# Double buffering of the graph-projection staging rows XGS between the ScalarE evacuation and the store to xg_dram

A Trainium2 kernel in raw Bass, reviewed for correctness before it was run.

## The reference

~~~python
import numpy as np
import jax
import jax.numpy as jnp
def _softmax(x, axis=-1):
    return jax.nn.softmax(x, axis=axis)
def _gelu(x):
    return jax.nn.gelu(x, approximate=True)
def _silu(x):
    return jax.nn.silu(x)
def _sigmoid(x):
    return jax.nn.sigmoid(x)
def _layernorm(x, axis=-1, eps=1e-05):
    m = jnp.mean(x, axis=axis, keepdims=True)
    v = jnp.var(x, axis=axis, keepdims=True)
    return (x - m) / jnp.sqrt(v + eps)
def _scatter_add(tgt, idx, src, axis=0):
    return tgt.at[idx].add(src)
def _segment_sum(src, seg, n):
    return jax.ops.segment_sum(src, seg, n)
kernel_name = 'mk_gps_d1_gnn_r32_65b0d6'
def setup_inputs(seed: int=0):
    np.random.seed(seed)
    _w = jnp.asarray
    def _rec_inputs():
        import jax
        import jax.numpy as jnp
        _gk = jax.random.key(seed)
        x = -0.0002117 + 1 * jax.random.normal(jax.random.fold_in(_gk, 1), (3125, 256), jnp.float32)
        _s = jax.random.randint(jax.random.fold_in(_gk, 2), (25000,), 0, 3125, jnp.int32)
        _d = jax.random.randint(jax.random.fold_in(_gk, 3), (25000,), 0, 3125, jnp.int32)
        _loop = jnp.arange(3125, dtype=jnp.int32)
        src = jnp.concatenate([_s, _d, _loop])
        dst = jnp.concatenate([_d, _s, _loop])
        _o = jnp.argsort(dst, stable=True)
        src = src[_o]
        dst = dst[_o]
        edge_weight = jax.random.uniform(jax.random.fold_in(_gk, 12), (53125,), jnp.float32, 0.0, 1)
        return (x, src, dst, edge_weight)
    x, src, dst, edge_weight = _rec_inputs()
    def _L0_gnn_setup():
        import jax, jax.numpy as jnp
        import numpy as np
        N_NODES = 3125
        N_EDGES = 100000
        D_IN = 256
        D_OUT = 256
        key = jax.random.key(seed)
        k1, k2, k3, k4, k5 = jax.random.split(key, 5)
        X = jax.random.normal(k1, (N_NODES, D_IN), dtype=jnp.float32)
        edge_row = jax.random.randint(k2, (N_EDGES,), 0, N_NODES, dtype=jnp.int32)
        edge_col = jax.random.randint(k3, (N_EDGES,), 0, N_NODES, dtype=jnp.int32)
        edge_val = jax.random.uniform(k4, (N_EDGES,), dtype=jnp.float32)
        W = jax.random.normal(k5, (D_OUT, D_IN), dtype=jnp.float32) * (6.0 / (D_IN + D_OUT)) ** 0.5
        b = jnp.zeros((D_OUT,), dtype=jnp.float32)
        return {'X': X, 'edge_row': edge_row, 'edge_col': edge_col, 'edge_val': edge_val, 'W': W, 'b': b}
    _L0_gnn_all = _L0_gnn_setup()
    _L0_gnn_in = {k: v for k, v in _L0_gnn_all.items() if k in ('W', 'b')}
    del _L0_gnn_all
    def _L0_mix_setup():
        import jax, jax.numpy as jnp
        import numpy as np
        N, F, C, H = (32, 128, 256, 8)
        D = C // H
        EPS_ATTN = 1e-06
        EPS_LN = 1e-05
        def layer_norm(x, g, b):
            mu = jnp.mean(x, axis=-1, keepdims=True)
            var = jnp.var(x, axis=-1, keepdims=True)
            return (x - mu) * jax.lax.rsqrt(var + EPS_LN) * g + b
        key = jax.random.key(seed)
        ks = jax.random.split(key, 8)
        s = 1.0 / np.sqrt(C)
        return {'x': jax.random.normal(ks[0], (N, F, C), jnp.float32), 'Wqkv': jax.random.uniform(ks[1], (3 * C, C), jnp.float32, -s, s), 'ln1_g': jnp.ones((C,), jnp.float32), 'ln1_b': jnp.zeros((C,), jnp.float32), 'W1': jax.random.uniform(ks[2], (C, C), jnp.float32, -s, s), 'b1': jax.random.uniform(ks[3], (C,), jnp.float32, -s, s), 'W2': jax.random.uniform(ks[4], (C, C), jnp.float32, -s, s), 'b2': jax.random.uniform(ks[5], (C,), jnp.float32, -s, s), 'ln2_g': jnp.ones((C,), jnp.float32), 'ln2_b': jnp.zeros((C,), jnp.float32)}
    _L0_mix_all = _L0_mix_setup()
    _L0_mix_in = {k: v for k, v in _L0_mix_all.items() if k in ('Wqkv', 'ln1_g', 'ln1_b', 'W1', 'b1', 'W2', 'b2', 'ln2_g', 'ln2_b')}
    del _L0_mix_all
    def _L0_ffn_setup():
        import math
        import jax, jax.numpy as jnp
        import numpy as np
        CAPACITY_FACTOR = 1.25
        TOP_K = 2
        LN_EPS = 1e-05
        def _layer_norm(x, gamma, beta):
            mu = jnp.mean(x, axis=-1, keepdims=True)
            var = jnp.var(x, axis=-1, keepdims=True)
            return (x - mu) * jax.lax.rsqrt(var + LN_EPS) * gamma + beta
        key = jax.random.key(seed)
        ks = jax.random.split(key, 4)
        B, S, D, F, E = (8, 128, 256, 512, 8)
        x = jax.random.normal(ks[0], (B, S, D), dtype=jnp.float32)
        Wr = jax.random.normal(ks[1], (D, E), dtype=jnp.float32) / np.sqrt(D)
        br = jnp.zeros((E,), jnp.float32)
        W1 = jax.random.normal(ks[2], (E, D, F), dtype=jnp.float32) / np.sqrt(D)
        b1 = jnp.zeros((E, F), jnp.float32)
        W2 = jax.random.normal(ks[3], (E, F, D), dtype=jnp.float32) / np.sqrt(F)
        b2 = jnp.zeros((E, D), jnp.float32)
        gamma = jnp.ones((D,), jnp.float32)
        beta = jnp.zeros((D,), jnp.float32)
        return {'x': x, 'Wr': Wr, 'br': br, 'W1': W1, 'b1': b1, 'W2': W2, 'b2': b2, 'gamma': gamma, 'beta': beta}
    _L0_ffn_all = _L0_ffn_setup()
    _L0_ffn_in = {k: v for k, v in _L0_ffn_all.items() if k in ('Wr', 'br', 'W1', 'b1', 'W2', 'b2', 'gamma', 'beta')}
    del _L0_ffn_all
    return {'x': x, 'src': src, 'dst': dst, 'edge_weight': edge_weight, 'L0_gnn_W': _L0_gnn_in['W'], 'L0_gnn_b': _L0_gnn_in['b'], 'L0_mix_Wqkv': _L0_mix_in['Wqkv'], 'L0_mix_ln1_g': _L0_mix_in['ln1_g'], 'L0_mix_ln1_b': _L0_mix_in['ln1_b'], 'L0_mix_W1': _L0_mix_in['W1'], 'L0_mix_b1': _L0_mix_in['b1'], 'L0_mix_W2': _L0_mix_in['W2'], 'L0_mix_b2': _L0_mix_in['b2'], 'L0_mix_ln2_g': _L0_mix_in['ln2_g'], 'L0_mix_ln2_b': _L0_mix_in['ln2_b'], 'L0_ffn_Wr': _L0_ffn_in['Wr'], 'L0_ffn_br': _L0_ffn_in['br'], 'L0_ffn_W1': _L0_ffn_in['W1'], 'L0_ffn_b1': _L0_ffn_in['b1'], 'L0_ffn_W2': _L0_ffn_in['W2'], 'L0_ffn_b2': _L0_ffn_in['b2'], 'L0_ffn_gamma': _L0_ffn_in['gamma'], 'L0_ffn_beta': _L0_ffn_in['beta']}
def reference(x, src, dst, edge_weight, L0_gnn_W, L0_gnn_b, L0_mix_Wqkv, L0_mix_ln1_g, L0_mix_ln1_b, L0_mix_W1, L0_mix_b1, L0_mix_W2, L0_mix_b2, L0_mix_ln2_g, L0_mix_ln2_b, L0_ffn_Wr, L0_ffn_br, L0_ffn_W1, L0_ffn_b1, L0_ffn_W2, L0_ffn_b2, L0_ffn_gamma, L0_ffn_beta):
    import jax
    import jax.numpy as jnp
    def _L0_gnn_ref(X, edge_row, edge_col, edge_val, W, b):
        import jax, jax.numpy as jnp
        import numpy as np
        N_NODES = 3125
        N_EDGES = 100000
        D_IN = 256
        D_OUT = 256
        msgs = edge_val[:, None] * X[edge_col]
        h = jax.ops.segment_sum(msgs, edge_row, num_segments=N_NODES)
        return h @ W.T + b
    def _L0_mix_ref(x, Wqkv, ln1_g, ln1_b, W1, b1, W2, b2, ln2_g, ln2_b):
        import jax, jax.numpy as jnp
        import numpy as np
        N, F, C, H = (32, 128, 256, 8)
        D = C // H
        EPS_ATTN = 1e-06
        EPS_LN = 1e-05
        def layer_norm(x, g, b):
            mu = jnp.mean(x, axis=-1, keepdims=True)
            var = jnp.var(x, axis=-1, keepdims=True)
            return (x - mu) * jax.lax.rsqrt(var + EPS_LN) * g + b
        n, f, c = x.shape
        qkv = jnp.einsum('nfc,oc->nfo', x, Wqkv)
        q, k, v = jnp.split(qkv, 3, axis=-1)
        q = q.reshape(n, f, H, D)
        k = k.reshape(n, f, H, D)
        v = v.reshape(n, f, H, D)
        q = jax.nn.elu(q) + 1.0
        k = jax.nn.elu(k) + 1.0
        kv = jnp.einsum('nshd,nshm->nhmd', k, v)
        ksum = jnp.sum(k, axis=1)
        z = 1.0 / (jnp.einsum('nlhd,nhd->nlh', q, ksum) + EPS_ATTN)
        t = jnp.einsum('nlhd,nhmd,nlh->nlhm', q, kv, z)
        t = t.reshape(n, f, c)
        x1 = layer_norm(t + x, ln1_g, ln1_b)
        h = jax.nn.gelu(jnp.einsum('nfc,oc->nfo', x1, W1) + b1, approximate=False)
        y = jnp.einsum('nfc,oc->nfo', h, W2) + b2
        return layer_norm(y + x1, ln2_g, ln2_b)
    def _L0_ffn_ref(x, Wr, br, W1, b1, W2, b2, gamma, beta):
        import math
        import jax, jax.numpy as jnp
        import numpy as np
        CAPACITY_FACTOR = 1.25
        TOP_K = 2
        LN_EPS = 1e-05
        def _layer_norm(x, gamma, beta):
            mu = jnp.mean(x, axis=-1, keepdims=True)
            var = jnp.var(x, axis=-1, keepdims=True)
            return (x - mu) * jax.lax.rsqrt(var + LN_EPS) * gamma + beta
        B, S, D = x.shape
        E = Wr.shape[1]
        N = B * S
        K = TOP_K
        logits = jnp.mean(x, axis=1) @ Wr + br
        routing_weights = jax.nn.softmax(logits, axis=-1)
        capacity = float(math.ceil(N * CAPACITY_FACTOR / E))
        expected_loads = routing_weights.sum(axis=0) * (N / B)
        scale = jnp.where(expected_loads > capacity, capacity / expected_loads, 1.0)
        routing_weights = jax.nn.softmax(routing_weights * scale, axis=-1)
        rw_tok = jnp.broadcast_to(routing_weights[:, None, :], (B, S, E)).reshape(N, E)
        top_w, top_i = jax.lax.top_k(rw_tok, K)
        top_w = jax.nn.softmax(top_w, axis=-1)
        xf = x.reshape(N, D)
        h = jax.nn.gelu(jnp.einsum('nd,edf->enf', xf, W1) + b1[:, None, :], approximate=False)
        y = jnp.einsum('enf,efd->end', h, W2) + b2[:, None, :]
        w_dense = jnp.zeros((N, E), x.dtype).at[jnp.arange(N)[:, None], top_i].add(top_w)
        out = jnp.einsum('ne,end->nd', w_dense, y).reshape(B, S, D)
        out = _layer_norm(out + x, gamma, beta)
        return out
    xn = _layernorm(x, axis=-1)
    x = x + _L0_gnn_ref(xn, src, dst, edge_weight, L0_gnn_W, L0_gnn_b) + _L0_mix_ref(xn[None], L0_mix_Wqkv, L0_mix_ln1_g, L0_mix_ln1_b, L0_mix_W1, L0_mix_b1, L0_mix_W2, L0_mix_b2, L0_mix_ln2_g, L0_mix_ln2_b)[0]
    x = x + _L0_ffn_ref(_layernorm(x, axis=-1)[None], L0_ffn_Wr, L0_ffn_br, L0_ffn_W1, L0_ffn_b1, L0_ffn_W2, L0_ffn_b2, L0_ffn_gamma, L0_ffn_beta)[0]
    return x
_drawn_inputs = setup_inputs
def setup_inputs(seed=0):
    import zlib
    import numpy as np
    out = dict(_drawn_inputs(seed))
    spreads = {'L0_gnn_b': (0.0, 0.362),
     'L0_mix_ln1_g': (1.0, 0.2),
     'L0_mix_ln1_b': (0.0, 0.374),
     'L0_mix_ln2_g': (1.0, 0.2),
     'L0_mix_ln2_b': (0.0, 0.389),
     'L0_ffn_br': (0.0, 0.1),
     'L0_ffn_b1': (0.0, 0.8),
     'L0_ffn_b2': (0.0, 0.702),
     'L0_ffn_gamma': (1.0, 0.2),
     'L0_ffn_beta': (0.0, 0.446)}
    factors = {'L0_mix_Wqkv': 8.0, 'L0_mix_b1': 24.791, 'L0_mix_b2': 7.294, 'L0_ffn_Wr': 8.0}
    for name, (base, spread) in spreads.items():
        noise = np.random.default_rng([zlib.crc32(name.encode()), seed]).standard_normal(out[name].shape)
        drawn = base * np.exp(spread * noise) if base else spread * noise
        out[name] = jnp.asarray(drawn.astype(out[name].dtype))
    for name, factor in factors.items():
        out[name] = (out[name] * factor).astype(out[name].dtype)
    return out
~~~

## The kernel before

This version passed the check below.

Parts that the change does not touch are left out, as marked.

~~~python
import concourse.bass as bass
from concourse import mybir
from contextlib import ExitStack, contextmanager
def gps_layer_program(nc, x, row, col, weight, gnn_wT, gnn_b, qkv_wT, ln1_g, ln1_b, mix_w1T, mix_b1,
                      mix_w2T, mix_b2, ln2_g, ln2_b, router_w, router_b, exp_w1, exp_b1, exp_w2, exp_b2,
                      ffn_g, ffn_b, out, xg_dram):
    f32, bf16, i32, u32 = mybir.dt.float32, mybir.dt.bfloat16, mybir.dt.int32, mybir.dt.uint32
    f32r = mybir.dt.float32r
    ALU, ACT, AX = mybir.AluOpType, mybir.ActivationFunctionType, mybir.AxisListType
    P = 128
    N, C = out.shape
    TILES = x.shape[0] // P
    PAIRS = TILES // 2
    LAST = N - (TILES - 1) * P
    H, HD = 8, C // 8
    HH = H // 2
    CC = C // P
    EPS_ATTN, EPS_LN = 1e-6, 1e-5
    NE, FF = exp_w1.shape[0], exp_w1.shape[2]
    FJ = FF // P
    TOPK = 2
    CAPACITY = float(-(-N * 5 // (4 * NE)))
    EK = row.shape[1]
    GC = 13
    NG = EK // GC
    LC = 64
    assert NG * GC == EK and NG % 4 == 0 and TILES + GC + (TILES * (P - 1)) // P <= LC
    HAND = 6
    HANDS = 3
    RC = HANDS * HAND
    ROUNDS = 2 * PAIRS
    COLS = -(-(EK + TILES - 1) // HAND) * HAND
    TAIL = COLS // HAND - ROUNDS * HANDS
    assert TAIL == 2 and COLS <= 512
    VE = P + HH
    NH = TOPK * FJ
    BLK = 2 * P
    UPS = 4
    NBLK = N // BLK
    EARLY = PAIRS // 2
    assert NBLK == PAIRS and NBLK % 2 == 0 and NH == 8
    ctx = ExitStack()
    with ctx:
        def sb(name, shape, dt=f32):
            return scope.enter_context(nc.sbuf_tensor(name, shape, dt))
        def sem(name):
            return ctx.enter_context(nc.semaphore(name))
        scope = ctx
        X = sb("X", [P, TILES * C])
        XN = sb("XN", [P, TILES * C])
        XS = sb("XS", [P, 2, C])
        ST = sb("ST", [P, TILES * 6])
        MV = sb("MV", [P, TILES, 2])
        SD = sb("SD", [P, TILES])
        RS = sb("RS", [P, TILES])
        NM = sb("NM", [P, TILES])
        ROWC = sb("ROWC", [P, 5, C])
        B2R, L2G, L2B, FG, FB = (ROWC[:, n, :] for n in range(5))
        carrier = sb("carrier", [P, 1])
        eps_ln = sb("eps_ln", [P, 1])
        ident = sb("ident", [P, P])
        iota = sb("iota", [P, P])
        iota_c = sb("iota_c", [P, COLS])
        ones = sb("ones", [P, P])
        onesb = sb("onesb", [P, P], bf16)
        from_here = sb("from_here", [P, P], bf16)
        row0 = sb("row0", [P, P], bf16)
        zeros = sb("zeros", [P, P])
        RW = sb("RW", [P, CC, NE])
        RB = sb("RB", [1, NE])
        mhalf = sb("mhalf", [P, 1])
        scope = ctx.enter_context(ExitStack())
        until_ffn = scope
        XT = sb("XT", [P, CC, 2, P])
        XGS = sb("XGS", [P, 2, C])
        QKVW = sb("QKVW", [P, CC, 3 * C])
        GW = sb("GW", [P, CC, C])
        W1 = sb("W1", [P, CC, C])
        W2 = sb("W2", [P, CC, C])
        L1G = sb("L1G", [P, CC])
        L1B = sb("L1B", [P, CC])
        GNB = sb("GNB", [P, C])
        B1C = sb("B1C", [P, CC])
        iota_i = sb("iota_i", [P, COLS], i32)
        local_p = sb("local_p", [P, 1])
        local_i = sb("local_i", [P, 1], i32)
        hmask = sb("hmask", [P, VE])
        SW = sb("SW", [P, COLS])
        SPI = sb("SPI", [P, COLS], i32)
        SLI = sb("SLI", [P, COLS], i32)
        SLO = sb("SLO", [P, COLS])
        SIX = sb("SIX", [P, COLS], i32)
        BID = sb("BID", [1, ROUNDS + 1, -(-RC // 4) * 4], i32)
        VX = sb("VX", [P, 2, CC, VE])
        scope = ctx.enter_context(ExitStack())
        EROW = sb("EROW", [P, EK], i32)
        ECOL = sb("ECOL", [P, EK], i32)
        EW = sb("EW", [P, EK])
        EBI = sb("EBI", [P, EK], i32)
        EBF = sb("EBF", [P, EK], bf16)
        ELO = sb("ELO", [P, EK], i32)
        EPCI = sb("EPCI", [P, EK], i32)
        EPC = sb("EPC", [P, EK])
        SLOT = sb("SLOT", [P, EK])
        SLOTI = EBI
        TMPI = sb("TMPI", [P, EK], i32)
        LANE = sb("LANE", [P, EK])
        LCOL = sb("LCOL", [P, EK])
        JMAP = sb("JMAP", [P, NG])
        JPAIR = sb("JPAIR", [P, NG // 2])
        sort_scope = scope
        scope = ctx.enter_context(ExitStack())
        RESTART = sb("RESTART", [P, EK], bf16)
        OH = sb("OH", [P, TILES, EK], bf16)
        SC = sb("SC", [P, TILES, EK], bf16)
        NT = TILES * NG
        CNT = sb("CNT", [P, TILES, NG])
        Q1 = sb("Q1", [P, TILES, NG])
        Q0 = sb("Q0", [P, TILES, NG])
        RSB = sb("RSB", [P, TILES, NG])
        Q1I = sb("Q1I", [P, TILES, NG], i32)
        Q0I = sb("Q0I", [P, TILES, NG], i32)
        QLI = sb("QLI", [P, TILES, NG], i32)
        F0, F1 = Q0, Q1
        TCH = sb("TCH", [P, NG, TILES])
        LINC = sb("LINC", [P, NG, TILES])
        LOFF = sb("LOFF", [P, NG, TILES])
        RSG = sb("RSG", [P, NG, TILES])
        TAB0 = sb("TAB0", [P, NG, TILES], bf16)
        TAB1 = sb("TAB1", [P, NG, TILES], bf16)
        DC = sb("DC", [P, NG, TILES])
        DD = LINC
        NBI = sb("NBI", [P, TILES], i32)
        NBF = sb("NBF", [P, TILES])
        CBI = sb("CBI", [P, TILES])
        CB = sb("CB", [P, TILES])
        CBD = sb("CBD", [P, TILES])
        CBP = sb("CBP", [P, 1])
        CMP = sb("CMP", [P, COLS])
        PRD = sb("PRD", [P, 2, TILES, GC])
        scope.close()
        scope = sort_scope
        LH = sb("LH", [P, 4, GC, LC])
        AS = sb("AS", [P, 4, GC, P])
        OI = sb("OI", [P, 4, GC, P])
        LD = sb("LD", [P, GC, P])
        GSW = sb("GSW", [P, 2, P])
        GSP = sb("GSP", [P, 2, P])
        OJ = sb("OJ", [P, 2, COLS])
        scope.close()
        scope = until_ffn
        QT = sb("QT", [P, CC, TILES * P])
        IDXS = sb("IDXS", [P, HANDS, HAND], i32)
        RING = sb("RING", [P, RC, C])
        SEL = sb("SEL", [P, HAND, P])
        NK = sb("NK", [P, 2, C])
        EXK = sb("EXK", [P, 2, C])
        KS = sb("KS", [P, 2, C])
        NQ = sb("NQ", [P, CC, 2 * P])
        QR = sb("QR", [P, CC, 2 * P])
        KR = sb("KR", [P, 2, C])
        EQ = sb("EQ", [P, CC, 2 * P])
        KVM = sb("KVM", [P, CC, VE])
        QS = sb("QS", [P, 2, CC, P])
        DEN = sb("DEN", [P, 2, H])
        RZ = sb("RZ", [P, 2, H])
        TX = sb("TX", [P, 2, C])
        TN = sb("TN", [P, 2, C])
# ... lines 169 to 173 left out
        HS = sb("HS", [P, CC, 2, P])
        scope.close()
        scope = ctx
        QH = sb("QH", [P, CC, TILES * P], f32r)
        QL = sb("QL", [P, CC, TILES * P], f32r)
        MEANR = sb("MEANR", [1, C])
        MEAN = sb("MEAN", [P, CC])
        R = sb("R", [1, 12, NE])
        RI = sb("RI", [1, NE], u32)
        WB = sb("WB", [P, TOPK])
# ... lines 184 to 190 left out
        HF = sb("HF", [P, UPS, BLK])
        Y = sb("Y", [P, 2, C])
        YN = sb("YN", [P, 2, C])
        YO = sb("YO", [P, 2, C])
# ... lines 195 to 199 left out
        QF = sb("QF", [P, CC, TILES * P])
# ... lines 201 to 204 left out
        HFH = sb("HFH", [P, 2, NH, BLK], f32r)
        HFL = sb("HFL", [P, 2, NH, BLK], f32r)
        bank = [ctx.enter_context(nc.psum_tensor(f"bank{n}", [P, 512], f32)) for n in range(8)]
# ... lines 208 to 222 left out
        g_done = [sem(f"g_done{s}") for s in range(2)]
        xg_evac = [sem(f"xg_evac{s}") for s in range(2)]
        xg_out = [sem(f"xg_out{s}") for s in range(2)]
        dve_step = sem("dve_step")
        act_step = sem("act_step")
# ... lines 228 to 295 left out
        mean_col = sem("mean_col")
        logits_done = sem("logits_done")
        r_shift = sem("r_shift")
        r_exp = sem("r_exp")
        topi_ready = sem("topi_ready")
        topw_ready = sem("topw_ready")
        wb_done = sem("wb_done")
        up_in = sem("up_in")
        down_in = sem("down_in")
        w2_scaled = sem("w2_scaled")
        up_done = sem("up_done")
        gelu_done = sem("gelu_done")
        hl_ready = sem("hl_ready")
        down_done = [sem(f"down_done{s}") for s in range(2)]
        y_read = [sem(f"y_read{s}") for s in range(2)]
        q_split = sem("q_split")
        w1_split = sem("w1_split")
        b2_ready = sem("b2_ready")
        res_ready = sem("res_ready")
        v3_ready = sem("v3_ready")
        rs3_ready = sem("rs3_ready")
        yo_ready = [sem(f"yo_ready{s}") for s in range(2)]
        out_done = [sem(f"out_done{s}") for s in range(2)]
        WEIGHTS_IN = 16 * 14
        block = ctx.enter_context(nc.Block())
        def tile(t):
            return bass.ds(t * C, C)
        def toks(t, n=P):
            return bass.ds(t * P, n)
        def first_of(i):
            return isinstance(i, int) and i == 0
        def per_chunk(m, i, s, n):
            return m[:, bass.ds((4 * i + s) * GC, GC)].rearrange("p (k o) -> p k o", o=1).to_broadcast([P, GC, n])
        def per_row(n):
            return iota[:, 0:n].rearrange("p (o m) -> p o m", o=1).to_broadcast([P, GC, n])
        class Chain:
            def __init__(self, eng, s):
                self.eng, self.s, self.n, self.local = eng, s, 0, 0
            def mark(self, ins):
                ins.then_inc(self.s, 1)
                self.n = self.n + 1
                self.local += 1
            def settle(self):
                self.eng.wait_ge(self.s, self.n)
            def link(self, ins):
                self.mark(ins)
                self.settle()
            @contextmanager
            def loop(self, trips, per, first=0):
                base = self.n
                with self.eng.Fori(first, first + trips) as i:
                    self.n, self.local = i * per + (base - first * per), 0
                    yield i
                    assert self.local == per, (self.local, per)
                self.n = base + trips * per
        @block.sync
        def _(sp):
            sp.dma_start(EROW[:, :], row).then_inc(e_in, 16)
            sp.dma_start(ECOL[:, :], col).then_inc(e_in, 16)
            sp.dma_start(EW[:, :], weight).then_inc(e_in, 16)
            sp.dma_start(X[:, :].rearrange("p (t c) -> p t c", c=C),
                         x.rearrange("(t p) c -> p t c", p=P)).then_inc(x_in, 16)
            sp.dma_start(GW[:, :, :], gnn_wT.rearrange("(c p) o -> p c o", p=P)).then_inc(gw_in, 16)
            sp.dma_start(QKVW[:, :, :], qkv_wT.rearrange("(c p) o -> p c o", p=P)).then_inc(w_in, 16)
            sp.dma_start(W1[:, :, :], mix_w1T.rearrange("(c p) o -> p c o", p=P)).then_inc(w_in, 16)
            sp.dma_start(W2[:, :, :], mix_w2T.rearrange("(c p) o -> p c o", p=P)).then_inc(w_in, 16)
            sp.dma_start(L1G[:, :], ln1_g).then_inc(w_in, 16)
            sp.dma_start(L1B[:, :], ln1_b).then_inc(w_in, 16)
            for dst, src in ((B2R, mix_b2), (L2G, ln2_g), (L2B, ln2_b),
                             (FG, ffn_g), (FB, ffn_b), (GNB[:, :], gnn_b)):
                sp.dma_start(dst, src.to_broadcast([P, C])).then_inc(w_in, 16)
            sp.dma_start(B1C[:, :], mix_b1).then_inc(w_in, 16)
            sp.dma_start(RW[:, :, :], router_w.rearrange("(c p) o -> p c o", p=P)).then_inc(w_in, 16)
            sp.dma_start(RB[:, :], router_b).then_inc(w_in, 16)
            def store_xg(i, slots):
                for s in slots:
                    sp.wait_ge(xg_evac[s], i + 1)
                    sp.dma_start(xg_dram[bass.ds((2 * i + s) * P, P), :], XGS[:, s, :]).then_inc(xg_out[s], 16)
            with sp.Fori(0, PAIRS) as i:
                store_xg(i, (0, 1))
            store_xg(PAIRS, (0,))
            sp.wait_ge(topi_ready, 1)
            chosen = []
            for e in range(TOPK):
                v = sp.value_load(RI[0:1, e:e + 1], min_val=0, max_val=NE - 1)
                sp.dma_start(FW1[:, e, :, :], exp_w1[bass.ds(v, 1), :, :].rearrange("e (c p) f -> p (e c) f", p=P)).then_inc(up_in, 16)
                sp.dma_start(FB1[:, e, :], exp_b1[bass.ds(v, 1), :, :].rearrange("e p j -> p (e j)")).then_inc(up_in, 16)
                chosen.append(v)
            for e, v in enumerate(chosen):
                sp.dma_start(FW2[:, e * FJ:(e + 1) * FJ, :], exp_w2[bass.ds(v, 1), :, :].rearrange("e (j p) d -> p (e j) d", p=P)).then_inc(down_in, 16)
                sp.dma_start(FB2[:, e, :], exp_b2[bass.ds(v, 1), :].to_broadcast([P, C])).then_inc(down_in, 16)
            def store_out(b, s, rows=P):
                sp.wait_ge(yo_ready[s], b + 1)
                sp.dma_start(out[bass.ds((2 * b + s) * P, rows), :], YO[0:rows, s, :]).then_inc(out_done[s], 16)
            with sp.Fori(0, NBLK) as b:
                store_out(b, 0)
                store_out(b, 1)
            store_out(NBLK, 0, LAST)
            for s in range(2):
                sp.wait_ge(out_done[s], 16 * (NBLK + (s == 0)))
        @block.gpsimd
        def _(pool):
            chain = Chain(pool, pool_step)
            chain.mark(pool.iota(iota_i[:, :], pattern=[[1, COLS]], base=0, channel_multiplier=0))
            chain.mark(pool.iota(local_i[:, :], pattern=[[0, 1]], base=0, channel_multiplier=1))
            chain.settle()
            pool.tensor_copy(iota[:, :], iota_i[:, 0:P]).then_inc(iota_ready, 1)
            for m in (ident, ones, zeros, onesb, from_here, row0, hmask):
                chain.mark(pool.memset(m[:, :], {"ident": 0.0, "zeros": 0.0, "from_here": -1.0}.get(m.name, 1.0)))
            chain.mark(pool.memset(RESTART[:, :], 1.0))
            chain.mark(pool.memset(RSB[:, :, :], 1.0))
            chain.mark(pool.memset(RSG[:, :, :], 1.0))
            chain.mark(pool.memset(eps_ln[:, :], EPS_LN))
            chain.mark(pool.memset(mhalf[:, :], -0.5))
            chain.mark(pool.memset(VX[:, :, :, :], 1.0))
            chain.settle()
            chain.mark(pool.affine_select(out=ident[:, :], in_=ident[:, :], compare_op=ALU.not_equal, fill=1.0,
                                          base=0, pattern=[[-1, P]], channel_multiplier=1))
            chain.mark(pool.affine_select(out=from_here[:, :], in_=from_here[:, :], compare_op=ALU.is_ge, fill=0.0,
                                          base=0, pattern=[[-1, P]], channel_multiplier=1))
            chain.mark(pool.affine_select(out=row0[:, :], in_=row0[:, :], compare_op=ALU.is_ge, fill=0.0,
                                          base=0, pattern=[[0, P]], channel_multiplier=-1))
            for base, cm, hs in ((0, 1, -HD), (HD - 1, -1, HD)):
                chain.link(pool.affine_select(out=hmask[:, 0:P].rearrange("p (h d) -> p h d", d=HD),
                                              in_=hmask[:, 0:P].rearrange("p (h d) -> p h d", d=HD),
                                              compare_op=ALU.is_ge, fill=0.0, base=base,
                                              pattern=[[hs, HH], [0, HD]], channel_multiplier=cm))
                chain.link(pool.affine_select(out=hmask[:, P:VE], in_=hmask[:, P:VE],
                                              compare_op=ALU.is_ge, fill=0.0, base=base,
                                              pattern=[[hs, HH]], channel_multiplier=cm))
            chain.mark(pool.memset(RESTART[:, :].rearrange("p (g k) -> p g k", k=GC)[:, :, 0:1], 0.0))
            chain.mark(pool.memset(RSB[:, :, 0:1], 0.0))
            chain.mark(pool.memset(RSG[:, :, 0:1], 0.0))
            chain.settle()
            pool.tensor_copy(iota_c[:, :], iota_i[:, :]).then_inc(pool_const, 1)
            def keep_xn(i, slots):
                for s in slots:
                    pool.wait_ge(xs_ready[s], i + 1)
                    pool.tensor_copy(XN[:, tile(2 * i + s)], XS[:, s, :]).then_inc(xn_kept[s], 1)
            with pool.Fori(0, PAIRS) as i:
                keep_xn(i, (0, 1))
            keep_xn(PAIRS, (0,))
            for t in range(2):
                pool.wait_ge(xs_ready[t], PAIRS + (t == 0))
            pool.wait_ge(w_in, WEIGHTS_IN)
            chain.link(pool.tensor_tensor(L2B, L2B, GNB[:, :], ALU.add))
            with pool.Fori(0, TILES) as t:
                pool.tensor_tensor(X[:, tile(t)], X[:, tile(t)], L2B, ALU.add).then_inc(x_biased, 1)
            def columns_and_rows(i):
                for s in range(4):
                    pool.wait_ge(lh_ready, 4 * i + (s + 1))
                    if not first_of(i):
                        pool.wait_ge(grp_done, 4 * i + (s - 3))
                    pool.tensor_tensor(AS[:, s, :, LC:2 * LC], LH[:, s, :, :], per_chunk(EPC, i, s, LC), ALU.mult).then_inc(ap_ready, 1)
            columns_and_rows(0)
            with pool.Fori(1, NG // 4) as i:
                columns_and_rows(i)
            GATHERED = 16 * HAND
            def stage(r, h):
                first = isinstance(r, int) and r == 0
                if not first:
                    pool.wait_ge(chunk_mm[1], r * (RC // 2) - (RC // 2 - (h + 1) * (HAND // 2)))
                    pool.wait_ge(gathered[h], r * GATHERED)
                pool.tensor_copy(IDXS[:, h, :], SIX[:, bass.ds(r * RC + h * HAND, HAND)]
                                 ).then_inc(idx_first if first else idx_staged[h], 1 if first else GATHERED)
            def gather(r, h):
                first = isinstance(r, int) and r == 0
                if first:
                    pool.wait_ge(idx_first, h + 1)
                else:
                    pool.wait_ge(slots_ready, 1)
                    pool.wait_ge(idx_staged[h], r * GATHERED)
                for k in range(HAND):
                    pool.indirect_dma_start(RING[:, h * HAND + k, :], None, xg_dram,
                                            bass.IndirectOffsetOnAxis(ap=IDXS[:, h, k:k + 1], axis=0)
                                            ).then_inc(gathered[h], 16)
            pool.wait_ge(slots_ready, 1)
            pool.wait_ge(xg_out[0], 16 * (PAIRS + 1))
            pool.wait_ge(xg_out[1], 16 * PAIRS)
            for h in range(HANDS):
                stage(0, h)
            for h in range(HANDS):
                gather(0, h)
            with pool.Fori(1, ROUNDS) as r:
                for h in range(HANDS):
                    stage(r, h)
                    gather(r, h)
            for h in range(TAIL):
                stage(ROUNDS, h)
                gather(ROUNDS, h)
            def split_input(i, slots):
                for s in slots:
                    pool.wait_ge(f_xt[s], i + 1)
                at = toks(2 * i, len(slots) * P)
                pool.tensor_tensor(QL[:, :, at], QF[:, :, at], QH[:, :, at].bitcast(f32), ALU.subtract).then_inc(q_split, 1)
            with pool.Fori(0, PAIRS) as i:
                split_input(i, (0, 1))
            split_input(PAIRS, (0,))
            def residuals(t):
                pool.tensor_tensor(XN[:, tile(t)], XN[:, tile(t)], B2C[:, :], ALU.add).then_inc(res_ready, 1)
                pool.tensor_tensor(X[:, tile(t)], X[:, tile(t)], FB, ALU.add).then_inc(res_ready, 1)
            def rstd3(n, s):
                pool.wait_ge(v3_ready, n + 1)
                pool.tensor_tensor(RS3[:, s:s + 1], VE3[:, s:s + 1], mhalf[:, :], ALU.pow).then_inc(rs3_ready, 1)
            pool.wait_ge(b2_ready, 1)
            for s in range(2):
                pool.wait_ge(f_xs[s], PAIRS + (s == 0))
            residuals(0)
            residuals(1)
            with pool.Fori(0, PAIRS - 1) as b:
                for s in range(2):
                    residuals(2 * b + (s + 2))
                    rstd3(2 * b + s, s)
            residuals(TILES - 1)
            rstd3(TILES - 3, 0)
            rstd3(TILES - 2, 1)
            rstd3(TILES - 1, 0)
        @block.scalar
        def _(act):
            act.wait_ge(pool_const, 1)
            act.wait_ge(aggr_done, 1)
            act.activation(SD[:, :], MV[:, :, 1], ACT.Sqrt, bias=eps_ln[:, 0:1]).then_inc(std_ready, 1)
            act.wait_ge(rstd_ready, 1)
            def normalise(i, s):
                act.wait_ge(tp_done[s], i)
                act.wait_ge(xn_kept[s], i)
                act.activation(XS[:, s, :], X[:, tile(2 * i + s)], ACT.Identity, bias=NM[:, bass.ds(2 * i + s, 1)],
                               scale=RS[:, bass.ds(2 * i + s, 1)]).then_inc(xs_ready[s], 1)
            def xg_evacuate(i, s):
                act.wait_ge(g_done[s], i + 1)
                act.wait_ge(xg_out[s], i * 16)
                act.copy(XGS[:, s, :], bank[1 + s][:, 0:C]).then_inc(xg_evac[s], 1)
            def xg_tiles(i, slots, following, before=True):
                for s in slots:
                    act.wait_ge(tp_done[s], i + 1)
                    act.wait_ge(g_done[s], i)
                    act.copy(XT[:, :, s, :], bank[3 * s][:, 0:C].rearrange("p (c n) -> p c n", n=P)).then_inc(xt_ready[s], 1)
                    if before:
                        xg_evacuate(i - 1, s)
                    if s in following:
                        normalise(i + 1, s)
            normalise(0, 0)
            normalise(0, 1)
            xg_tiles(0, (0, 1), (0, 1), before=False)
            with act.Fori(1, PAIRS - 1) as i:
                xg_tiles(i, (0, 1), (0, 1))
            xg_tiles(PAIRS - 1, (0, 1), (0,))
            xg_tiles(PAIRS, (0,), ())
            xg_evacuate(PAIRS - 1, 1)
            xg_evacuate(PAIRS, 0)
            chain = Chain(act, act_step)
            act.wait_ge(lanes_ready, 1)
            def lanes(i, s):
                if not first_of(i):
                    act.wait_ge(grp_done, 4 * i + (s - 3))
                act.wait_ge(oi_ready[2 - s], i + s // 2)
                for k in range(GC):
                    ins = act.activation(LD[:, k, :], iota[:, :], ACT.Abs, scale=-1.0, bias=LANE[:, bass.ds((4 * i + s) * GC + k, 1)])
                chain.link(ins)
                act.activation(OI[:, s, :, :], LD[:, :, :], ACT.Relu, scale=-1.0, bias=ones[:, 0:1]).then_inc(oi_ready[s], 1)
            def evacuate(i, j):
                act.wait_ge(placed[j], i)
                for u in range(2):
                    s = 2 * j + u
                    act.wait_ge(grp_done, 4 * i + (s + 1))
                    act.copy(GSW[u * LC:(u + 1) * LC, j, :], bank[s][0:LC, 0:P])
                    ins = act.copy(GSP[u * LC:(u + 1) * LC, j, :], bank[s][LC:2 * LC, 0:P])
                ins.then_inc(gs_ready[j], 1)
            def sort_step(i, before=True):
                lanes(i, 0)
                if before:
                    evacuate(i - 1, 1)
                lanes(i, 2)
                evacuate(i, 0)
            sort_step(0, before=False)
            with chain.loop(NG // 4 - 1, 2, first=1) as i:
                sort_step(i)
            evacuate(NG // 4 - 1, 1)
            for s in range(2):
                act.wait_ge(xn_kept[s], PAIRS + (s == 0))
                act.wait_ge(g_done[s], PAIRS + (s == 0))
            def loop_a(i, slots):
                for s in slots:
                    act.wait_ge(a_tp[s], i)
                    act.copy(XS[:, s, :], XN[:, tile(2 * i + s)]).then_inc(a_xs[s], 1)
                for s in slots:
                    act.wait_ge(a_tp[s], i + 1)
                    act.wait_ge(q_done, i)
                    act.copy(XT[:, :, s, :], bank[s][:, 0:C].rearrange("p (c n) -> p c n", n=P)).then_inc(a_xt[s], 1)
                for s in slots:
                    act.wait_ge(kv_done[s], i + 1)
                    act.wait_ge(ks_ready[s], i)
                    act.activation(NK[:, s, :], bank[2 + s][:, 0:C], ACT.Relu, scale=-1.0).then_inc(nk_ready[s], 1)
                    act.activation(KR[:, s, :], bank[2 + s][:, 0:C], ACT.Relu)
                    act.wait_ge(kvacc_done[s], i)
                    act.copy(VX[:, s, :, 0:P], bank[2 + s][:, C:2 * C].rearrange("p (c n) -> p c n", n=P)).then_inc(vx_ready[s], 1)
                    act.wait_ge(nk_ready[s], i + 1)
                    act.activation(EXK[:, s, :], NK[:, s, :], ACT.Exp, scale=-1.0).then_inc(ek_ready[s], 1)
                n = len(slots) * P
                q = bank[5][:, :].rearrange("p (c n) -> p c n", c=CC)[:, :, 0:n]
                act.wait_ge(q_done, i + 1)
                act.wait_ge(qt_ready, i)
                act.activation(NQ[:, :, 0:n], q, ACT.Relu, scale=-1.0).then_inc(nq_ready, 1)
                act.activation(QR[:, :, 0:n], q, ACT.Relu)
                act.wait_ge(nq_ready, i + 1)
                act.activation(EQ[:, :, 0:n], NQ[:, :, 0:n], ACT.Exp, scale=-1.0).then_inc(eq_ready, 1)
            with act.Fori(0, PAIRS) as i:
                loop_a(i, (0, 1))
            loop_a(PAIRS, (0,))
            def b_query(i, slots):
                for s in slots:
                    act.wait_ge(t_done[s], i)
                    act.wait_ge(qt_ready, PAIRS + 1)
                    act.copy(QS[:, s, :, :], QT[:, :, toks(2 * i + s)]).then_inc(qs_ready[s], 1)
            def b_std(i, slots, m, var, sd):
                act.wait_ge(var, i + 1)
# ... lines 612 to 652 left out
            def ffn_normalise(i, s):
                act.wait_ge(f_tp[s], i)
                act.activation(XS[:, s, :], X[:, tile(2 * i + s)], ACT.Identity, bias=NM[:, bass.ds(2 * i + s, 1)],
                               scale=RS[:, bass.ds(2 * i + s, 1)]).then_inc(f_xs[s], 1)
            def ffn_tiles(i, slots, following):
                for s in slots:
                    act.wait_ge(f_tp[s], i + 1)
                    turned = bank[s][:, 0:C].rearrange("p (c n) -> p c n", n=P)
                    act.copy(QH[:, :, toks(2 * i + s)], turned)
                    act.copy(QF[:, :, toks(2 * i + s)], turned).then_inc(f_xt[s], 1)
                    if s in following:
                        ffn_normalise(i + 1, s)
# ... lines 665 to 699 left out
        def _(dve):
            chain = Chain(dve, dve_step)
            V = nc.vector
# ... lines 703 to 717 left out
            UN = 5
            assert TILES % UN == 0
            def tile_statistics(t, done):
                V.bn_stats(ST[:, bass.ds(t * 6, 6)], X[:, tile(t)]).then_inc(done, 1)
            def statistics(tiles, done):
                with dve.Fori(0, tiles // UN) as n:
# ... lines 724 to 734 left out
            with chain.loop(TILES // UN, UN) as n:
                for m in range(UN):
                    b = n * UN + m
                    chain.mark(V.tensor_scalar(OH[:, bass.ds(b, 1), :].rearrange("p a k -> p (a k)"), EBF[:, :],
                                               iota[:, bass.ds(b, 1)], None, ALU.is_equal))
            dve.wait_ge(x_in, 16)
            statistics(TILES, stats_done)
# ... lines 742 to 745 left out
            def running_counts(b):
                V.tensor_tensor_scan(SC[:, bass.ds(b, 1), :].rearrange("p a k -> p (a k)"), RESTART[:, :],
                                     OH[:, bass.ds(b, 1), :].rearrange("p a k -> p (a k)"), 0.0,
                                     ALU.mult, ALU.add).then_inc(counted, 1)
            for b in range(UN - 2):
# ... lines 751 to 761 left out
            HB = TILES // 2
# ... lines 763 to 818 left out
            def slot_rank(g):
                at = lambda s: bass.ds((2 * g + s) * GC, GC)
                so_far = chain.n
                for s in range(2):
# ... lines 823 to 840 left out
            def pair_operands(i, j):
# ... lines 842 to 856 left out
                dve.wait_ge(placed[j], i)
                V.tensor_scalar(OJ[:, j, :], iota_c[:, :], JPAIR[:, bass.ds(2 * i + j, 1)], None, ALU.is_equal).then_inc(oj_ready[j], 1)
            pair_operands(0, 0)
            pair_operands(0, 1)
# ... lines 861 to 870 left out
            def targets(r, cols=RC):
                _, base = nc.values_load_multi_w_load_instructions(
                    BID[0:1, bass.ds(r, 1), 0:cols].rearrange("p a c -> p (a c)"), engines=[mybir.EngineType.DVE],
                    min_val=0, max_val=(TILES - 1) * C,
                    skip_runtime_bounds_check_because="BID counts the buckets whose first column is at or before the "
# ... lines 876 to 879 left out
            def select(r, h, k):
                at = bass.ds(r * RC + (h * HAND + k), 1)
                V.tensor_scalar(SEL[:, k, :], iota[:, :], SLO[:, at], SW[:, at], ALU.is_equal, ALU.mult).then_inc(sel_ready[k % 2], 1)
            def add(base, r, h, k):
                s = k % 2
                dve.wait_ge(chunk_mm[s], nth(r, h, k) + 1)
                dve.wait_ge(x_added[1 - s], nth(r, h, k + s) )
                xt = X[:, bass.ds(base[h * HAND + k], C)]
                V.tensor_tensor(xt, bank[6 + s][:, 0:C], xt, ALU.add).then_inc(x_added[s], 1)
            def hand(base, r, h, ks=range(HAND), final=False):
# ... lines 890 to 1010 left out
            with dve.Fori(0, TILES // UN) as n:
                for m in range(UN):
                    t = n * UN + m
                    V.tensor_scalar(XN[:, tile(t)], X[:, tile(t)], MV[:, bass.ds(t, 1), 0], RS[:, bass.ds(t, 1)],
                                    ALU.subtract, ALU.mult).then_inc(f_xn, 1)
            dve.wait_ge(mean_done, 1)
# ... lines 1017 to 1092 left out
        def _(pe):
            T = nc.tensor
# ... lines 1095 to 1104 left out
            def xg_tiles(i, slots, following):
                for s in slots:
                    pe.wait_ge(xt_ready[s], i + 1)
                    pe.wait_ge(xg_evac[s], i)
                    for c in range(CC):
                        ins = T.matmul(bank[1 + s][:, 0:C], XT[:, c, s, :], GW[:, c, :], start=(c == 0), stop=(c == CC - 1))
# ... lines 1111 to 1113 left out
            BEFORE = PAIRS // 3
# ... lines 1115 to 1118 left out
            HB = TILES // 2
# ... lines 1120 to 1130 left out
            def rank(g, s):
                G = 2 * g + s
                pe.wait_ge(rank_read[s], g)
                at = bass.ds(G * GC, GC)
                ps = bank[4 + s][:, 0:TILES * GC]
                tab = lambda m: m[:, bass.ds(G, 1), :].rearrange("p g (b o) -> p (g b) o", o=1).to_broadcast([P, TILES, GC])
                T.matmul(ps, onesb[:, :], SC[:, :, at], start=True, stop=False)
                T.matmul(ps, from_here[:, :], OH[:, :, at], start=False, stop=False)
# ... lines 1139 to 1318 left out
            def up(b, n, width):
                s = n % UPS
                e, j = divmod(n, FJ)
                f, at = slice(j * P, (j + 1) * P), bass.ds(b * BLK, width)
                if n == 0:
                    pe.wait_ge(q_split, b + 1)
# ... lines 1325 to 1349 left out
def kernel(**inputs):
# ... lines 1351 to 1382 left out
    for name, a in laid.items():
        a = _np.ascontiguousarray(a)
        arrays[f"in_{name}"] = a
        args.append(nc.dram_tensor(f"in_{name}", a.shape, _mybir.dt.from_np(a.dtype), kind="ExternalInput").ap())
    f32 = _mybir.dt.float32
    args.append(nc.dram_tensor("out_0", (n, c), f32, kind="ExternalOutput").ap())
    args.append(nc.dram_tensor("xg_rows", (tiles * 128, c), f32, kind="Internal").ap())
# ... lines 1390 to 1393 left out
~~~

## The change

The staging buffer for the projected node rows grows from one slot to two slots per bank parity, so that ScalarE can empty a PSUM bank while the previous store of that parity is still on its way to `xg_dram`. The slot is chosen by `i % 2 * 2 + s` on both the ScalarE and the SP side. The wait on the store moves behind the copy, so each copy relies on the wait made one trip earlier, which covers the store made two trips earlier from the same slot.

~~~diff
--- before.py
+++ after.py
@@ -71,9 +71,9 @@
         mhalf = sb("mhalf", [P, 1])
         scope = ctx.enter_context(ExitStack())
         until_ffn = scope
         XT = sb("XT", [P, CC, 2, P])
-        XGS = sb("XGS", [P, 2, C])
+        XGS = sb("XGS", [P, 4, C])
         QKVW = sb("QKVW", [P, CC, 3 * C])
         GW = sb("GW", [P, CC, C])
         W1 = sb("W1", [P, CC, C])
         W2 = sb("W2", [P, CC, C])
@@ -369,9 +369,9 @@
             sp.dma_start(RB[:, :], router_b).then_inc(w_in, 16)
             def store_xg(i, slots):
                 for s in slots:
                     sp.wait_ge(xg_evac[s], i + 1)
-                    sp.dma_start(xg_dram[bass.ds((2 * i + s) * P, P), :], XGS[:, s, :]).then_inc(xg_out[s], 16)
+                    sp.dma_start(xg_dram[bass.ds((2 * i + s) * P, P), :], XGS[:, bass.ds(i % 2 * 2 + s, 1), :].rearrange("p t c -> p (t c)")).then_inc(xg_out[s], 16)
             with sp.Fori(0, PAIRS) as i:
                 store_xg(i, (0, 1))
             store_xg(PAIRS, (0,))
             sp.wait_ge(topi_ready, 1)
@@ -522,10 +522,10 @@
                 act.activation(XS[:, s, :], X[:, tile(2 * i + s)], ACT.Identity, bias=NM[:, bass.ds(2 * i + s, 1)],
                                scale=RS[:, bass.ds(2 * i + s, 1)]).then_inc(xs_ready[s], 1)
             def xg_evacuate(i, s):
                 act.wait_ge(g_done[s], i + 1)
+                act.copy(XGS[:, bass.ds(i % 2 * 2 + s, 1), :].rearrange("p t c -> p (t c)"), bank[1 + s][:, 0:C]).then_inc(xg_evac[s], 1)
                 act.wait_ge(xg_out[s], i * 16)
-                act.copy(XGS[:, s, :], bank[1 + s][:, 0:C]).then_inc(xg_evac[s], 1)
             def xg_tiles(i, slots, following, before=True):
                 for s in slots:
                     act.wait_ge(tp_done[s], i + 1)
                     act.wait_ge(g_done[s], i)
~~~

## The check

The check is the build for the chip, then a run in the instruction-level simulator with its race detector on. The run must end, and the outputs must be finite and agree with the reference within bounds. The ways it can end:

A. it passes
B. a data race: two accesses to the same memory (SBUF, PSUM or DRAM) that nothing orders, a PSUM bank conflict among them
C. a semaphore race: a wait that different increments can meet, or an increment or clear that is not ordered with a wait and can change what the wait sees
D. deadlock or hang: instructions wait on each other for ever, whether the build finds the cycle, the simulator stops, or the run times out
E. NaN or inf turns up in an output or on the way
F. wrong values: finite, but they differ from the reference by more than the check allows
G. a read of memory that was never written or still holds another tile's data, or an access out of bounds
H. the build refuses the kernel: no space, an operand or instruction that the hardware rules do not allow, or a check of the builder such as low-precision accumulation
I. the chip stops the program with an error

## The review, before the run

Sizes: `x` has 25 tiles, so `TILES = 25` and `PAIRS = 12`. Parity 0 makes 13 stores and parity 1 makes 12.

**Slot indices.** Writer and reader both use `bass.ds(i % 2 * 2 + s, 1)`. In the ScalarE loop the argument is `i - 1` with `i` starting at 1, so it is never negative. The static tail `xg_evacuate(PAIRS, 0)` and `store_xg(PAIRS, (0,))` both give slot 0. The rearranged views are `[P, C]`, as before. A remainder of a loop variable appears nowhere else in the code shown. A dynamic SBUF source for an SP DMA is also new. Both are small build risks.

**XGS reuse, by counts.** Copy `i` overwrites the slot of store `i-2`. The wait that ended `xg_evacuate(i-1, s)` was `xg_out[s] >= (i-1)*16`. If every 16 came whole and in order, that would cover stores 0 to `i-2`, and the distance would be right.

**xg_out[s], the doubtful place.** Before the change, `act.wait_ge(xg_out[s], i * 16)` stood ahead of the copy. Store `i` could not be issued until stores 0 to `i-1` had fully landed, so at most one DMA was in flight per semaphore.

Now the copy comes first and raises `xg_evac[s]` to `i+1`. That releases SP's `sp.wait_ge(xg_evac[s], i + 1)`, and store `i` starts while store `i-1` may still be running. Both add 16 to the same `xg_out[s]`.

Take `s = 0`, `i = 1`. The copy fills slot 2 and store 1 is released. ScalarE then waits for `xg_out[0] >= 16`. Store 0 can contribute 10 and store 1 can contribute 6, or store 1 can supply all 16. The wait passes with store 0 still reading slot 0, and copy 2 writes slot 0.

Nothing else orders store 0's completion before copy 2:
- SP never waits on `xg_out`.
- PE waits only on `xg_evac`.
- The common SP queue does not help. The Trainium skill's "DMA: Bandwidth & Descriptors" says completion is not FIFO per issuing engine, and that two DMAs in flight on one semaphore can satisfy the earlier one's threshold together. It asks for one semaphore per in-flight slot.

Four slots now share two semaphores. The ambiguous wait comes before the overwriting copy, so a semaphore check should speak before a data-race report. Escape is possible if the detector takes DMAs of one queue to complete in order.

**Other semaphores.**
- `xg_evac[s]` is incremented only by ScalarE, in order. SP's `i + 1` and PE's `i` thresholds stay unambiguous.
- `g_done[s] >= i + 1` still precedes the bank read, and PE still waits on `xg_evac[s] >= i` before rewriting `bank[1 + s]`.
- The pool's final waits, `16 * (PAIRS + 1)` and `16 * PAIRS`, are full totals. All rows are in DRAM before the gathers.

**Deadlock.** The wait after copy `i` needs only store `i-1`, which was released by copy `i-1`. SP issues in the same parity order. No cycle.

**Space.** XGS grows by 2 KiB per partition. The peak is the first sort scope: about 64.2 kB of permanent buffers, 34.8 kB up to `VX`, 19.3 kB of edge buffers and 88.9 kB including `OH` and `SC`. That is about 207 kB against roughly 213 kB (208 KiB) usable. It fits with small slack.

**Aliasing.** Buffers above XGS shift by 2 KiB relative to the later FFN buffers. Those are written only after X is final, which follows the gathers and so the last XGS stores.

**Uninitialised reads and numerics.** Each slot is copied before its store, and no arithmetic changes.

The least trusted place is `act.wait_ge(xg_out[s], i * 16)` behind the copy.

Chances: A 14%, B 8%, C 66%, D 1%, E 0%, F 1%, G 1%, H 8%, I 1%.

Forecast: C

## The result

The version failed with a semaphore race.

~~~text
SemaphoreRace: SP (I-97) increments semaphore 123:xg_out0 from 16 to 32 and is not ordered after Activation (I-702)'s wait for it >= 16, which can be met by SP (I-97) (incremented it to 16) and also by this update: on hardware the wait may pass after either.
~~~

## The repair

A later version passed the same check. Against the failing version:

~~~diff
--- before.py
+++ after.py
@@ -66,19 +66,19 @@
         from_here = sb("from_here", [P, P], bf16)
         row0 = sb("row0", [P, P], bf16)
         zeros = sb("zeros", [P, P])
         RW = sb("RW", [P, CC, NE])
         RB = sb("RB", [1, NE])
         mhalf = sb("mhalf", [P, 1])
         scope = ctx.enter_context(ExitStack())
         until_ffn = scope
         XT = sb("XT", [P, CC, 2, P])
-        XGS = sb("XGS", [P, 4, C])
+        XGS = sb("XGS", [P, 2, 2, C])
         QKVW = sb("QKVW", [P, CC, 3 * C])
         GW = sb("GW", [P, CC, C])
         W1 = sb("W1", [P, CC, C])
         W2 = sb("W2", [P, CC, C])
         L1G = sb("L1G", [P, CC])
         L1B = sb("L1B", [P, CC])
         GNB = sb("GNB", [P, C])
         B1C = sb("B1C", [P, CC])
         iota_i = sb("iota_i", [P, COLS], i32)
@@ -361,25 +361,27 @@
             sp.dma_start(W2[:, :, :], mix_w2T.rearrange("(c p) o -> p c o", p=P)).then_inc(w_in, 16)
             sp.dma_start(L1G[:, :], ln1_g).then_inc(w_in, 16)
             sp.dma_start(L1B[:, :], ln1_b).then_inc(w_in, 16)
             for dst, src in ((B2R, mix_b2), (L2G, ln2_g), (L2B, ln2_b),
                              (FG, ffn_g), (FB, ffn_b), (GNB[:, :], gnn_b)):
                 sp.dma_start(dst, src.to_broadcast([P, C])).then_inc(w_in, 16)
             sp.dma_start(B1C[:, :], mix_b1).then_inc(w_in, 16)
             sp.dma_start(RW[:, :, :], router_w.rearrange("(c p) o -> p c o", p=P)).then_inc(w_in, 16)
             sp.dma_start(RB[:, :], router_b).then_inc(w_in, 16)
-            def store_xg(i, slots):
-                for s in slots:
-                    sp.wait_ge(xg_evac[s], i + 1)
-                    sp.dma_start(xg_dram[bass.ds((2 * i + s) * P, P), :], XGS[:, bass.ds(i % 2 * 2 + s, 1), :].rearrange("p t c -> p (t c)")).then_inc(xg_out[s], 16)
-            with sp.Fori(0, PAIRS) as i:
-                store_xg(i, (0, 1))
-            store_xg(PAIRS, (0,))
+            def store_xg(h, q, n=2):
+                for s in range(n):
+                    sp.wait_ge(xg_evac[s], 2 * h + (q + 1))
+                sp.dma_start(xg_dram[bass.ds((4 * h + 2 * q) * P, n * P), :].rearrange("(t p) c -> p t c", p=P),
+                             XGS[:, q, 0:n, :]).then_inc(xg_out[q], 16)
+            with sp.Fori(0, PAIRS // 2) as h:
+                store_xg(h, 0)
+                store_xg(h, 1)
+            store_xg(PAIRS // 2, 0, n=1)
             sp.wait_ge(topi_ready, 1)
             chosen = []
             for e in range(TOPK):
                 v = sp.value_load(RI[0:1, e:e + 1], min_val=0, max_val=NE - 1)
                 sp.dma_start(FW1[:, e, :, :], exp_w1[bass.ds(v, 1), :, :].rearrange("e (c p) f -> p (e c) f", p=P)).then_inc(up_in, 16)
                 sp.dma_start(FB1[:, e, :], exp_b1[bass.ds(v, 1), :, :].rearrange("e p j -> p (e j)")).then_inc(up_in, 16)
                 chosen.append(v)
             for e, v in enumerate(chosen):
                 sp.dma_start(FW2[:, e * FJ:(e + 1) * FJ, :], exp_w2[bass.ds(v, 1), :, :].rearrange("e (j p) d -> p (e j) d", p=P)).then_inc(down_in, 16)
@@ -464,20 +466,20 @@
                     pool.wait_ge(idx_first, h + 1)
                 else:
                     pool.wait_ge(slots_ready, 1)
                     pool.wait_ge(idx_staged[h], r * GATHERED)
                 for k in range(HAND):
                     pool.indirect_dma_start(RING[:, h * HAND + k, :], None, xg_dram,
                                             bass.IndirectOffsetOnAxis(ap=IDXS[:, h, k:k + 1], axis=0)
                                             ).then_inc(gathered[h], 16)
             pool.wait_ge(slots_ready, 1)
-            pool.wait_ge(xg_out[0], 16 * (PAIRS + 1))
-            pool.wait_ge(xg_out[1], 16 * PAIRS)
+            pool.wait_ge(xg_out[0], 16 * (PAIRS // 2 + 1))
+            pool.wait_ge(xg_out[1], 16 * (PAIRS // 2))
             for h in range(HANDS):
                 stage(0, h)
             for h in range(HANDS):
                 gather(0, h)
             with pool.Fori(1, ROUNDS) as r:
                 for h in range(HANDS):
                     stage(r, h)
                     gather(r, h)
             for h in range(TAIL):
@@ -515,40 +517,41 @@
             act.wait_ge(pool_const, 1)
             act.wait_ge(aggr_done, 1)
             act.activation(SD[:, :], MV[:, :, 1], ACT.Sqrt, bias=eps_ln[:, 0:1]).then_inc(std_ready, 1)
             act.wait_ge(rstd_ready, 1)
             def normalise(i, s):
                 act.wait_ge(tp_done[s], i)
                 act.wait_ge(xn_kept[s], i)
                 act.activation(XS[:, s, :], X[:, tile(2 * i + s)], ACT.Identity, bias=NM[:, bass.ds(2 * i + s, 1)],
                                scale=RS[:, bass.ds(2 * i + s, 1)]).then_inc(xs_ready[s], 1)
-            def xg_evacuate(i, s):
-                act.wait_ge(g_done[s], i + 1)
-                act.copy(XGS[:, bass.ds(i % 2 * 2 + s, 1), :].rearrange("p t c -> p (t c)"), bank[1 + s][:, 0:C]).then_inc(xg_evac[s], 1)
-                act.wait_ge(xg_out[s], i * 16)
-            def xg_tiles(i, slots, following, before=True):
+            def xg_evacuate(h, q, s):
+                act.wait_ge(g_done[s], 2 * h + (q + 1))
+                act.wait_ge(xg_out[q], h * 16)
+                act.copy(XGS[:, q, s, :], bank[1 + s][:, 0:C]).then_inc(xg_evac[s], 1)
+            def xg_tiles(i, slots, following, before=None):
                 for s in slots:
                     act.wait_ge(tp_done[s], i + 1)
                     act.wait_ge(g_done[s], i)
                     act.copy(XT[:, :, s, :], bank[3 * s][:, 0:C].rearrange("p (c n) -> p c n", n=P)).then_inc(xt_ready[s], 1)
                     if before:
-                        xg_evacuate(i - 1, s)
+                        xg_evacuate(*before, s)
                     if s in following:
                         normalise(i + 1, s)
             normalise(0, 0)
             normalise(0, 1)
-            xg_tiles(0, (0, 1), (0, 1), before=False)
-            with act.Fori(1, PAIRS - 1) as i:
-                xg_tiles(i, (0, 1), (0, 1))
-            xg_tiles(PAIRS - 1, (0, 1), (0,))
-            xg_tiles(PAIRS, (0,), ())
-            xg_evacuate(PAIRS - 1, 1)
-            xg_evacuate(PAIRS, 0)
+            xg_tiles(0, (0, 1), (0, 1))
+            with act.Fori(0, PAIRS // 2 - 1) as h:
+                for q in range(2):
+                    xg_tiles(2 * h + (q + 1), (0, 1), (0, 1), before=(h, q))
+            xg_tiles(PAIRS - 1, (0, 1), (0,), before=(PAIRS // 2 - 1, 0))
+            xg_tiles(PAIRS, (0,), (), before=(PAIRS // 2 - 1, 1))
+            xg_evacuate(PAIRS // 2 - 1, 1, 1)
+            xg_evacuate(PAIRS // 2, 0, 0)
             chain = Chain(act, act_step)
             act.wait_ge(lanes_ready, 1)
             def lanes(i, s):
                 if not first_of(i):
                     act.wait_ge(grp_done, 4 * i + (s - 3))
                 act.wait_ge(oi_ready[2 - s], i + s // 2)
                 for k in range(GC):
                     ins = act.activation(LD[:, k, :], iota[:, :], ACT.Abs, scale=-1.0, bias=LANE[:, bass.ds((4 * i + s) * GC + k, 1)])
                 chain.link(ins)
~~~

## Which parts matter

Each of these was run through the same check:

- only the part of the repair at lines 75 to 75 (from `XGS = sb("XGS", [P, 4, C])`) of the failing version: was refused by the build ("IndexError: For AP AP { tensor: Py(0x7f47c4c27880), offset: Int(0), ap: BoxedI64Pairs([[1024, 128], [512, 2], [256, 2], [1, 256]]), const_val: None, runtime_checks: RuntimeChecks(None), dep_tracking_offset: None }, index DynSlice(start=RuntimeValue(val=BinaryOp(left=RuntimeValue(val=BinaryOp(left=RuntimeValue(val=RegisterHandles(handles=(RegisterHandle(name="SP_SP___fori_71_i_snap_74", engine=SP),)), min_val=0, max_val=11, guaranteed_mod_val=0, out_of_modulus=1), right=RuntimeValue(val=2, min_val=2, max_val=2, guaranteed_mod_val=0, out_of_modulus=2), op=")
- only the part of the repair at lines 370 to 376 (from `def store_xg(i, slots):`) of the failing version: was refused by the build ("IndexError: too many indices for AP: access pattern is 3-dimensional, but 4 were indexed /   line 1392, in kernel: gps_layer_program(nc, *args) /   line 351, in gps_layer_program: @block.sync")
- only the part of the repair at lines 473 to 474 (from `pool.wait_ge(xg_out[0], 16 * (PAIRS + 1))`) of the failing version: failed with a semaphore race, as before
- the repair without its part at lines 75 to 75 (from `XGS = sb("XGS", [P, 4, C])`) of the failing version: was refused by the build ("IndexError: too many indices for AP: access pattern is 3-dimensional, but 4 were indexed /   line 1393, in kernel: gps_layer_program(nc, *args) /   line 351, in gps_layer_program: @block.sync")
- the repair without its part at lines 370 to 376 (from `def store_xg(i, slots):`) of the failing version: was refused by the build ("IndexError: For AP AP { tensor: Py(0x7f2a1c21f920), offset: Int(0), ap: BoxedI64Pairs([[1024, 128], [512, 2], [256, 2], [1, 256]]), const_val: None, runtime_checks: RuntimeChecks(None), dep_tracking_offset: None }, index DynSlice(start=RuntimeValue(val=BinaryOp(left=RuntimeValue(val=BinaryOp(left=RuntimeValue(val=RegisterHandles(handles=(RegisterHandle(name="SP_SP___fori_71_i_snap_74", engine=SP),)), min_val=0, max_val=11, guaranteed_mod_val=0, out_of_modulus=1), right=RuntimeValue(val=2, min_val=2, max_val=2, guaranteed_mod_val=0, out_of_modulus=2), op=")
- the repair without its part at lines 473 to 474 (from `pool.wait_ge(xg_out[0], 16 * (PAIRS + 1))`) of the failing version: deadlocked ("DeadlockException: Deadlock detected! / simulate(): machine quiescent with 9 timeline(s) still parked — deadlock: /   core 0 I-110: parked on SemWait { wait: SyncWait { sync_type: semaphore, id: 231, ant_name: Some("topi_ready"), wait_mode: sem_ge_imm, wait_value: Some(1), wait_reg: None }, receive_overhead_ns: 0 }")

## Why

The fault is the order of the last two lines in `xg_evacuate`, taken together with the one semaphore `xg_out[s]` that all stores of a parity share. In the failing version the copy comes first and carries `.then_inc(xg_evac[s], 1)`. The wait `act.wait_ge(xg_out[s], i * 16)` follows it.

**The message, counted out.** A threshold of 16 on `xg_out[0]` belongs to evacuation 1 of parity 0. That evacuation is called as `xg_evacuate(i - 1, s)` in the ScalarE loop trip with `i = 2`.

1. Copy 0 raises `xg_evac[0]` to 1. SP passes `sp.wait_ge(xg_evac[s], i + 1)` and issues store 0, which takes `xg_out[0]` to 16.
2. Copy 1 fills slot 2 and raises `xg_evac[0]` to 2. Nothing in front of it waits for store 0, because the wait made behind copy 0 had threshold 0.
3. SP is now free to issue store 1, which takes `xg_out[0]` from 16 to 32.
4. ScalarE reaches its wait for 16.

Store 1's increment depends on copy 1 and not on that wait, so both stores can be in flight when ScalarE waits. The same SP instruction, I-97, makes both increments on different loop trips. That is why the tool names it as what met the wait and also as the unordered update.

The threshold itself is the right number. If stores completed whole and in order, 16 would mean that slot 0 is free for copy 2. A shared counter cannot say which store filled it. Moving the wait to the next call as `(i - 1) * 16` would leave the same two stores in flight (not run).

**What removes it.** Two parts of the repair act together:
- In `xg_evacuate(h, q, s)`, `act.wait_ge(xg_out[q], h * 16)` stands ahead of the copy.
- `xg_out` is now indexed by the staging half `q`. Store `(h, q)` waits for both copies into that half, and each of those copies has already waited for all `h` earlier stores of the half.

At most one store is therefore in flight on each `xg_out[q]`, and its increment is ordered after both waits. The two halves may still be in flight together, each on its own semaphore. This cures the fault and keeps the double buffering.

**What follows from the new form.**
- The `[P, 2, 2, C]` shape has to agree with its users. Either side of that change alone is refused by the build over indexing, so those runs say nothing about the race.
- Joining two tiles into one DMA lets two semaphores serve four slots.
- The Pool thresholds only follow the new store counts. Alone they leave the race as before. Without them the repair deadlocks: `xg_out[0]` ends at 16 × 7 = 112, while Pool waits for 16 × 13 = 208 before its gathers.

In that deadlock run, SP's wait on `topi_ready` stands after all its `xg_rows` stores in code order, so SP has nothing more to add. The message counts nine parked timelines, and the text printed shows one of them, a wait on `topi_ready`, which in the code shown is SP's. That Pool's wait is the root comes from the arithmetic.

**Not settled.** The ScalarE part was not run alone, nor was the repair without it. Moving the wait back ahead of the copy with four slots, at `i * 16`, should also silence the race, at the cost of one store in flight per parity (not run).

## On a chip

It could do harm on a chip: the wait for 16 may pass while store 0 still reads slot 0, copy 2 then overwrites that slot, and some rows of tile 0 in `xg_dram` would receive rows of tile 4. The Trainium skill's "DMA: Bandwidth & Descriptors" supports the mechanism and reports stale data on trn2 when two DMAs in flight shared one semaphore. No chip run of this kernel is shown, and store 0 starts a whole trip earlier, so how often it would happen is unknown.

## The review in hindsight

The review was right, and the step that decided it was following the copy's own increment: copy 1 "releases SP's `sp.wait_ge(xg_evac[s], i + 1)`, and store `i` starts while store `i-1` may still be running". It did so for `s = 0`, `i = 1`, the very wait for 16 on `xg_out0` that the tool reported. It also first granted that the threshold was numerically right, and then asked whether the counter could tell the two stores apart.

One statement is too strong: "or store 1 can supply all 16". Both stores move 128 partitions, so by the rule for the number of engines each should use the same 16. A semaphore increment lands only after earlier writes of its engine. Store 1's share on an engine therefore comes after store 0's share on that engine, and store 1 cannot supply all 16 while store 0 is unfinished. The 10 and 6 split is the sound example: six engines have finished both stores, four have finished only store 0, and six have finished neither. The forecast does not depend on the slip, because the tool only needs the second increment to be unordered with both the wait and the first increment.

## What to carry to other kernels

When a buffer gets more slots so that two DMAs may be in flight while a wait takes the count of only one of them, give each slot, or each group moved by one DMA, its own completion semaphore. A threshold that counts correctly in order is not enough on a shared one. When a wait is moved behind an instruction that raises a semaphore, follow that increment to the DMA it releases and ask whether that DMA increments the counter being waited on. When stores are joined, recompute every later wait on their total; leaving the old totals in place here ended in a deadlock.
